# A change to a kernel

A Trainium2 kernel in raw Bass for eight cores. Each change is traced through the code before it is run; then its result is given, and at the end why.

## The inputs

The reference program's inputs, by name, type and shape, before any split over the cores:

~~~text
x: float32 [1, 96, 512, 512]
L0_conv_qkv_w: float32 [288, 96]
L0_conv_qkv_b: float32 [288]
L0_conv_dw_w: float32 [288, 1, 3, 3]
L0_conv_dw_b: float32 [288]
L0_conv_proj_w: float32 [96, 96]
L0_conv_proj_b: float32 [96]
L0_conv_temperature: float32 [6, 1, 1]
L0_conv_rel_bias_table: float32 [225, 6]
L0_ffn_W1: float32 [384, 96]
L0_ffn_b1: float32 [384]
L0_ffn_W2: float32 [96, 384]
L0_ffn_b2: float32 [96]
~~~

## The kernel

This version passes the check below. Parts that the changes do not touch are left out, as marked.

~~~python
import concourse.bass as bass
from concourse import mybir
from contextlib import ExitStack
FP32, FP16, FP8 = mybir.dt.float32, mybir.dt.float16, mybir.dt.float8e5
ALU, ACT, AX = mybir.AluOpType, mybir.ActivationFunctionType, mybir.AxisListType
CORES = 8
WS = 8
NP = WS * WS
NW = 8
PX = NW * NP
NQ = PX // 128
STEPS = (0, -1, 1)
XB = 4
CB = 2
OB = 2
def qkv_row_order(C, PC):
    rows = [range(0, C), range(2 * C, 2 * C + PC), range(C, 2 * C), range(2 * C + PC, 2 * C + 2 * PC),
            range(2 * C + 2 * PC, 3 * C)]
    return [i for r in rows for i in r]
def metaformer_block_kernel(nc, x_chan, x_pix, conv_rows, dw_taps, matrices, rel_table, out):
    N, C = x_chan.shape[0], x_chan.shape[1]
    HEADS = rel_table.shape[0]
    HD = C // HEADS
    PAIRS = HEADS // 2
    PC = 2 * HD
    KA = C + 1
    CONV = 3 * C
    WIDE = 2 * 128
    DY = 3 * CONV
    E = 128 - C
    KR = 3 * E + 6
    MT = (matrices.shape[1] - 128 - NW // 2 * PC - 7 - NP - C) // (1 + 128 + C)
    HID = MT * 128
    SIDE = 2 * WS - 1
    REL_RUN = (WS - 1) * SIDE + WS
    TILE_M = [C + PC, C + PC, PC]
    ctx = ExitStack()
    with ctx:
        ctx.enter_context(nc.allow_non_contiguous_dma(reason="small weights and the bias table"))
        def sb(name, shape, dt=FP32):
            return ctx.enter_context(nc.sbuf_tensor(name, shape, dt))
        def sem(name):
            return ctx.enter_context(nc.semaphore(name))
# ... lines 44 to 49 left out
        ident = part(128, 128)
        head_mask = part(C, NW // 2 * PC)
        row_parity, col_parity = part(C, 2), part(128, 2)
# ... lines 53 to 90 left out
        xa = sb("xa", [128, 2, PX], FP16)
        xb = sb("xb", [128, 2, PX], FP16)
        xr = sb("xr", [KR, 2, PX], FP16)
        qv_sb = sb("qv_sb", [C + PC, XB, PX])
        kv_sb = sb("kv_sb", [C + PC, XB, PX])
        v2_sb = sb("v2_sb", [NW // 2 * PC, XB, 2 * NP])
        qk_sq = sb("qk_sq", [C, 2, PX])
        qk_ss = sb("qk_ss", [C, 2, NW])
        qk_cl = sb("qk_cl", [C, 2, NW])
# ... lines 100 to 106 left out
        kx = sb("kx", [C, 2, NW, 2, NP])
        qT = sb("qT", [128, NW // 2, C])
        kT = sb("kT", [128, NW // 2, C])
        p_sp = sb("p_sp", [128, 2, PAIRS, NW // 2, 2, NP])
        z_sp = sb("z_sp", [128, PAIRS, NW // 2, 2])
        rz_sp = sb("rz_sp", [128, PAIRS, NW // 2, 2])
        vz = sb("vz", [128, NW // 2, 2, C])
        g_ch = sb("g_ch", [C, NW, PC])
        gm_ch = sb("gm_ch", [C, NW])
        gs_ch = sb("gs_ch", [C, NW, PC])
        e_ch = sb("e_ch", [C, NW, PC])
        z_ch = sb("z_ch", [C, NW])
        rz_ch = sb("rz_ch", [C, NW])
        a_ch = sb("a_ch", [C, NW, PC])
        aT_ch = sb("aT_ch", [C, 2, NW, PC])
        u_sb = sb("u_sb", [C, PX])
        att_sb = sb("att_sb", [C, PX])
        x1 = sb("x1", [C, 2, PX])
        x2q = sb("x2q", [C, PX], FP8)
        h16 = sb("h16", [128, MT, PX], FP16)
        hb16 = sb("hb16", [128, MT, PX], FP16)
        hq = sb("hq", [128, MT, PX], FP8)
        f16 = sb("f16", [C, PX], FP16)
        fb16 = sb("fb16", [C, PX], FP16)
        o_sb = sb("o_sb", [C, OB, PX])
        conv_ps = [ctx.enter_context(nc.psum_tensor(f"conv_ps{j}", [128, PX], FP32)) for j in range(3)]
        turn_ps = ctx.enter_context(nc.psum_tensor("turn_ps", [128, 2, 512], FP32))
        wide_ps = ctx.enter_context(nc.psum_tensor("wide_ps", [128, 3, 512], FP32))
# ... lines 135 to 142 left out
        s_o = [sem(f"s_o{i}") for i in range(OB)]
        s_thirds = [sem(f"s_thirds{i}") for i in range(2)]
        s_kx = [sem(f"s_kx{i}") for i in range(2)]
        names = ("cva cvb cvc qv kv v2 qsq ksq qss kss qkcl qkln qky qkta qktb qkr qn kn "
                 "tq tk qT kT sp p_sp z_sp rz_sp gps g_ch gm_ch gs_ch "
                 "e_ch z_ch rz_ch a_ch aT_ch vps vz ups u_sb attps att_sb yps x1 x2ps x2q hps h16 hb16 hq fps f16 "
                 "fb16 out xps1 xh_hi xh_lo xT2 xs2").split()
        names += "st1 st2 mv1 mv2 lnvar lnlog lny lnta lntb lnr lnnb xn1 xn2".split()
        done = {n: sem("s_" + n) for n in names}
        def after(eng, name, unit, per=1):
            if 0 <= unit < N:
                eng.wait_ge(done[name], (unit + 1) * per)
        def after_latest(eng, *steps):
            for step in steps:
                if 0 <= step[1] < N:
                    return after(eng, *step)
        def live(unit):
            return 0 <= unit < N
        LAG = 5
        def after_set(eng, name, u):
            eng.wait_ge(done[name], u + 1)
        def sides(u):
            return slice(0 if live(u) else 1, 2 if live(u - LAG) else 1)
        PARTS = [STEPS[i] + 1 for i in range(3)]
        UPPER_MOVES = 2
        MOVES = 8
        BIAS_MOVES = 3
        THIRDS = 5
        PARTED = HEADS
        def parted(eng, unit):
            if 0 <= unit < N:
                eng.wait_ge(s_kx[unit % 2], 16 * PARTED * (unit // 2 + 1))
        ROW = WS * 2
        def by_pair(ap):
            return ap.rearrange("p (i r m) -> p i r m", r=WS, m=ROW)
        def unpaired(ap):
            return ap.rearrange("p (i n h) -> p i h n", n=NP, h=2)
        def by_half(ap):
            return ap.rearrange("p (i h n) -> p i h n", n=NP, h=2)
        def per_window(ap):
            return ap.rearrange("p (w n) -> p w n", n=NP)
        SLOTS = range(-5, N - 3)
        LAST_SLOTS = range(N - 3, N + 2)
        def units(t):
            return t + 5, t + 4, t + 3, t + 2, t + 1, t, t - 1
        def last_units(t):
            return *units(t)[3:], (t - 2 if t > LAST_SLOTS[0] else -1)
        FILLS = 6
        PREPS = 6
        TURNS = 6
        block = ctx.enter_context(nc.Block())
        @block.sync
        def _(sp):
# ... lines 196 to 199 left out
            def load_chan(u):
                if live(u):
                    after(sp, "x1", u - CB)
                    sp.dma_start(xc[:, u % CB, :], x_chan[u]).then_inc(s_xc[u % CB], 16)
            def part_heads(n):
                after(sp, "kn", n)
                after(sp, "sp", n - 2, PAIRS)
                for h in range(HEADS):
                    rows_h = slice(h * HD, (h + 1) * HD)
                    sp.dma_start(kx[rows_h, n % 2, :, h % 2, :], per_window(kn[rows_h, :])).then_inc(s_kx[n % 2], 16)
            def move_thirds(a):
                after(sp, "xh_hi", a)
                side = a % 2
                sp.dma_start(xa[C:128, side, :], xa[E:2 * E, side, :]).then_inc(s_thirds[side], 16)
                sp.dma_start(xb[C:128, side, :], xa[0:E, side, :]).then_inc(s_thirds[side], 16)
                for dy in STEPS:
                    r0, r1 = max(0, -dy), WS - max(0, dy)
                    sp.dma_start(by_pair(xr[(dy + 1) * E:(dy + 2) * E, side, :])[:, :, r0:r1, :],
                                 by_pair(xa[2 * E:C, side, :])[:, :, r0 + dy:r1 + dy, :]).then_inc(s_thirds[side], 16)
# ... lines 219 to 243 left out
            for t in SLOTS:
                b, a, c, n, s, m, g = units(t)
                if live(n):
                    part_heads(n)
                if live(a):
                    move_thirds(a)
                load_chan(m + CB)
# ... lines 251 to 255 left out
            for t in LAST_SLOTS:
                n, s, m, g, f = last_units(t)
                if live(n):
                    part_heads(n)
                load_chan(m + CB)
                if live(f):
                    after(sp, "out", f)
# ... lines 263 to 266 left out
        def _(act):
# ... lines 268 to 279 left out
            for i, dy in enumerate(PARTS):
                act.wait_ge(s_fold, i + 1)
                nc.scalar.activation(fold_hi[:, dy, :], folded[:, dy, :], ACT.Copy).then_inc(s_hi, 1)
            def evacuate(u, j, dst, name, sq_name, sum_name):
                nc.scalar.activation(by_half(dst[:, u % XB, :]), unpaired(conv_ps[j][:, :]), ACT.Copy,
                                     scale=unscale[:, j:j + 1]).then_inc(done[name], 1)
                after(act, sum_name, u - 1)
                nc.scalar.activation(qk_sq[:, j, :], conv_ps[j][0:C, :], ACT.Square,
                                     scale=unscale[0:C, j:j + 1]).then_inc(done[sq_name], 1)
            def evacuate_v2(c):
                after(act, "cvc", c)
                nc.scalar.activation(v2_sb[:, c % XB, :].rearrange("p (h n) -> p h n", h=2),
                                     conv_ps[2][:, 0:2 * NP].rearrange("p (n h) -> p h n", h=2), ACT.Copy,
                                     scale=unscale[:, 2:3]).then_inc(done["v2"], 1)
            def spatial_exp(s, r):
                act.wait_ge(done["sp"], s * PAIRS + r + 1)
                nc.scalar.activation(p_sp[:, s % 2, r, :, :, :].rearrange("p w a n -> p (w a n)"), wide_ps[:, r, :],
                                     ACT.Exp).then_inc(done["p_sp"], 1)
            def weighted_v(m):
                after(act, "ups", m)
                nc.scalar.activation(u_sb[:, :].rearrange("p (w h n) -> p h w n", h=2, n=NP),
                                     wide_ps[0:C, 0:2, 0:PX // 2].rearrange("p h (w n) -> p h w n", n=NP),
                                     ACT.Copy).then_inc(done["u_sb"], 1)
            def guess_norms(n):
                after(act, "qkcl", n)
                nc.scalar.activation(qk_ln[:, :, :], qk_cl[:, :, :], ACT.Ln).then_inc(done["qkln"], 1)
                after(act, "qkln", n)
                nc.scalar.activation(qk_y[:, :, :], qk_ln[:, :, :], ACT.Exp, scale=-0.5)\
                  .then_inc(done["qky"], 1)
            def spatial_exps(s):
                after(act, "ups", s - 2)
                after(act, "z_sp", s - 2)
                for r in range(PAIRS):
                    spatial_exp(s, r)
            def channel_exp(s):
                after(act, "gs_ch", s)
                nc.scalar.activation(e_ch[:, :, :], gs_ch[:, :, :], ACT.Exp).then_inc(done["e_ch"], 1)
            def attended(m):
                after(act, "attps", m)
                nc.scalar.activation(att_sb[:, :], wide_ps[0:C, 1, :], ACT.Copy).then_inc(done["att_sb"], 1)
            def eight_bits(g, bank):
                after(act, "x2ps", g)
                nc.scalar.activation(x2q[:, :], conv_ps[bank][0:C, :], ACT.Copy, saturate=False)\
                  .then_inc(done["x2q"], 1)
            def hidden_sums(g):
                after(act, "hps", g)
                nc.scalar.activation(h16[:, :, :], wide_ps[:, :, :], ACT.Copy).then_inc(done["h16"], 1)
            def turned_qk(n):
                after(act, "tq", n)
                nc.scalar.activation(qT[:, :, :].rearrange("p a c -> p (a c)"), turn_ps[:, 0, 0:NQ * C],
                                     ACT.Copy).then_inc(done["qT"], 1)
                after(act, "tk", n)
                nc.scalar.activation(kT[:, :, :].rearrange("p a c -> p (a c)"), turn_ps[:, 1, 0:NQ * C],
                                     ACT.Copy).then_inc(done["kT"], 1)
            def hidden_bits(g):
                after(act, "hb16", g, MT)
                nc.scalar.activation(hq[:, :, :], hb16[:, :, :], ACT.Copy, saturate=False)\
                  .then_inc(done["hq"], 1)
            def attended_pixels(m):
                after(act, "xT2", m)
                nc.scalar.activation(x1_pix[:, :, :].rearrange("p j c -> p (j c)"), conv_ps[2][:, 0:NQ * C],
                                     ACT.Copy).then_inc(done["xs2"], 1)
            def network_sums(g, bank):
                after(act, "fps", g)
                after(act, "fb16", g - 1)
                nc.scalar.activation(f16[:, :], bank[0:C, :], ACT.Copy).then_inc(done["f16"], 1)
            for t in SLOTS:
# ... lines 347 to 354 left out
                if live(m):
                    weighted_v(m)
                if live(s):
                    spatial_exps(s)
                if live(s):
                    channel_exp(s)
                if live(a):
                    after(act, "xps1", a)
                    nc.scalar.activation(xa[0:C, a % 2, :], conv_ps[1][0:C, :], ACT.Copy)\
# ... lines 364 to 366 left out
                    for dy in range(3):
                        act.dma_start(conv_r[3 * E + 3 + dy:3 * E + 4 + dy, :], fold_lo[C:KA, dy, :])\
                           .then_inc(s_bias, 16)
                if live(m):
                    attended(m)
                if live(g):
                    eight_bits(g, 2)
                if live(g):
                    hidden_sums(g)
                if live(n):
                    turned_qk(n)
                if live(g):
                    hidden_bits(g)
                if live(m):
                    attended_pixels(m)
                if live(c):
                    after(act, "cva", c)
                    evacuate(c, 0, qv_sb, "qv", "qsq", "qss")
                if live(g):
                    network_sums(g, wide_ps[:, 2, :])
                if b > 0 and (live(b) or live(m)):
                    guess(b)
# ... lines 389 to 418 left out
        def _(dve):
# ... lines 420 to 445 left out
            def statistics(i, u, src):
                for j in range(NQ):
                    nc.vector.bn_stats(ln_st[:, i - 1, j, :], src(j)).then_inc(done[f"st{i}"], 1)
                after(dve, f"st{i}", u, NQ)
                for j in range(NQ):
                    nc.vector.bn_aggr(ln_mv[:, i - 1, j, :], ln_st[:, i - 1, j, :]).then_inc(done[f"mv{i}"], 1)
# ... lines 452 to 484 left out
            def refine_norms(u, step):
                if step == 0:
                    after(dve, "qky", u)
                    nc.vector.scalar_tensor_tensor(qk_ta[:, :, :], qk_y[:, :, :], -0.5, qk_y[:, :, :],
                                                   ALU.mult, ALU.mult).then_inc(done["qkta"], 1)
                if step == 1:
                    after(dve, "qkta", u)
                    nc.vector.tensor_tensor(qk_tb[:, :, :], qk_ta[:, :, :], qk_cl[:, :, :], ALU.mult)\
                      .then_inc(done["qktb"], 1)
                if step == 2:
                    after(dve, "qktb", u)
                    nc.vector.scalar_tensor_tensor(qk_r[:, :, :], qk_tb[:, :, :], 1.5, qk_y[:, :, :],
                                                   ALU.add, ALU.mult).then_inc(done["qkr"], 1)
            def unit_norm(n, j, dst, src, name):
                nc.vector.tensor_tensor(per_window(dst), per_window(src[0:C, n % XB, :]),
                                        qk_r[:, j, :].unsqueeze(2).to_broadcast([C, NW, NP]),
                                        ALU.mult).then_inc(done[name], 1)
            def fold(i, dy):
                def tiles(ap):
                    return ((ap[:, 0:3 * WIDE], 0, WIDE), (ap[:, 3 * WIDE:DY], WIDE, CONV))
                for (dst, o0, o1), (taps, _, _) in zip(tiles(folded[:, dy, :]), tiles(dw_all[:, dy, :])):
                    last = nc.vector.tensor_tensor(
                        dst.rearrange("p (k o) -> p k o", k=3),
                        wT[:, o0:o1].unsqueeze(1).to_broadcast([KA, 3, o1 - o0]),
                        taps.rearrange("p (k o) -> p k o", k=3), ALU.mult)
                if i == 0:
                    last.then_inc(s_middle, 1)
                    dve.wait_ge(s_middle, 1)
                    for dst, o0, o1 in tiles(folded[:, dy, :]):
                        centre = dst[:, o1 - o0:2 * (o1 - o0)]
                        last = nc.vector.tensor_tensor(centre, centre, turn_ps[0:KA, 1, o0:o1], ALU.add)
                last.then_inc(s_fold, 1)
# ... lines 517 to 571 left out
            def scale_scores(s):
                after(dve, "gps", s)
                nc.vector.scalar_tensor_tensor(
                    g_ch[:, :, :].rearrange("p (h w) c -> p h (w c)", h=2), turn_ps[0:C, :, 0:NW // 2 * PC],
                    temp_col, head_mask.unsqueeze(1).to_broadcast([C, 2, NW // 2 * PC]),
                    ALU.mult, ALU.add).then_inc(done["g_ch"], 1)
            def channel_max(s):
                after(dve, "g_ch", s)
                nc.vector.tensor_reduce(gm_ch[:, :], g_ch[:, :, :], AX.X, ALU.max).then_inc(done["gm_ch"], 1)
            def norm_q(n):
                after(dve, "sp", n - 2, PAIRS)
                after(dve, "tq", n - 2)
                after(dve, "qkr", n)
                unit_norm(n, 0, qn[:, n % 2, :], qv_sb, "qn")
            def norm_k(n):
                after(dve, "tk", n - 1)
                parted(dve, n - 1)
                unit_norm(n, 1, kn[:, :], kv_sb, "kn")
            def shift_scores(s):
                after(dve, "gm_ch", s)
                nc.vector.tensor_tensor(gs_ch[:, :, :], g_ch[:, :, :],
                                        gm_ch[:, :].unsqueeze(2).to_broadcast([C, NW, PC]),
                                        ALU.subtract).then_inc(done["gs_ch"], 1)
            def channel_sums(s):
                after(dve, "e_ch", s)
                nc.vector.tensor_reduce(z_ch[:, :], e_ch[:, :, :], AX.X, ALU.add).then_inc(done["z_ch"], 1)
# ... lines 598 to 600 left out
            def channel_weights(s):
                after(dve, "rz_ch", s)
                nc.vector.tensor_tensor(a_ch[:, :, :], e_ch[:, :, :],
                                        rz_ch[:, :].unsqueeze(2).to_broadcast([C, NW, PC]),
                                        ALU.mult).then_inc(done["a_ch"], 1)
# ... lines 606 to 616 left out
            def spatial_sums(s):
                after(dve, "p_sp", s, PAIRS)
                nc.vector.tensor_reduce(z_sp[:, :, :, :].rearrange("p r w a -> p (r w a)"),
                                        p_sp[:, s % 2, :, :, :, :].rearrange("p r w a n -> p (r w a) n"), AX.X, ALU.add)\
                  .then_inc(done["z_sp"], 1)
            def turn_weights(s):
                after(dve, "a_ch", s)
                nc.vector.transpose(aT_ch[:, s % 2, :, :].rearrange("p w c -> p (w c)"),
                                    a_ch[:, :, :].rearrange("p w d -> p (w d)")).then_inc(done["aT_ch"], 1)
            def spatial_inverse(s):
                after(dve, "z_sp", s)
                nc.vector.reciprocal(rz_sp[:, :, :, :], z_sp[:, :, :, :]).then_inc(done["rz_sp"], 1)
            def statistics_2(m):
                after(dve, "xs2", m)
                statistics(2, m, lambda j: x1_pix[:, j, :])
            def divide_v(s):
                after(dve, "rz_sp", s)
                after(dve, "vps", s)
                turned = turn_ps[:, 0, 0:NQ * C].rearrange("p (w r a d) -> p w r a d", r=PAIRS, a=2, d=HD)
                for par in range(2):
                    nc.vector.tensor_tensor(
                        vz[:, :, par, :].rearrange("p w (r a d) -> p w r a d", a=2, d=HD)[:, :, :, par, :],
                        turned[:, :, :, par, :],
                        rz_sp[:, :, :, par].rearrange("p r w -> p w r").unsqueeze(3)
                        .to_broadcast([128, NW // 2, PAIRS, HD]), ALU.mult).then_inc(done["vz"], 1)
            def network_bias(g):
                after(dve, "f16", g)
                after(dve, "out", g - 1)
                nc.vector.tensor_scalar(fb16[:, :], f16[:, :], b2_f[:, 0:1], None, ALU.add)\
                  .then_inc(done["fb16"], 1)
            for t in SLOTS:
# ... lines 648 to 652 left out
                if a > 0 and (live(a) or live(g)):
                    for step in range(4):
                        refine(a, step)
                if live(s):
                    scale_scores(s)
                if live(n):
                    refine_norms(n, 0)
                    refine_norms(n, 1)
                if live(n):
                    refine_norms(n, 2)
                if live(s):
                    channel_max(s)
                if live(n):
                    norm_q(n)
                if live(s):
                    shift_scores(s)
                if live(n):
                    norm_k(n)
                if live(b):
                    dve.wait_ge(s_xp[b % XB], 16 * (b // XB + 1))
                    statistics(1, b, lambda j: xp[:, b % XB, j, :])
                if live(s):
# ... lines 675 to 679 left out
                                            ALU.subtract).then_inc(done["xh_lo"], 1)
                if live(s):
                    channel_weights(s)
                if live(m):
                    add_input(m)
                if live(g):
                    hidden_bias(g)
                if live(s):
                    spatial_sums(s)
                    turn_weights(s)
                setup_between(b, s)
                if live(s):
# ... lines 692 to 700 left out
            for t in LAST_SLOTS:
# ... lines 702 to 719 left out
                    norm_k(n)
                if live(f):
                    network_bias(f)
                if live(s):
                    shift_scores(s)
                    channel_sums(s)
                if live(s):
# ... lines 727 to 742 left out
        @block.gpsimd
        def _(pool):
            fills = ((b_scaled[:, :, :], 0.0), (eps[:, 0, :], 1e-6), (eps[:, 1, :], 1e-5),
                     (xr[0:3 * E, :, :], 0.0), (kx[:, :, :, :, :], 0.0), (vz[:, :, :, :], 0.0))
            for i, (dst, value) in enumerate(fills):
                nc.gpsimd.memset(dst, value).then_inc(s_fill, 1)
                pool.wait_ge(s_fill, i + 1)
            def normalise(i, u, src):
# ... lines 751 to 779 left out
        def _(pe):
# ... lines 781 to 788 left out
            def conv(c, j, first, last):
                def cols(dx):
                    return slice((dx + 1) * WIDE + j * 128, (dx + 1) * WIDE + (j + 1) * 128)
                for k in range(first, last + 1):
                    dy, dx = (STEPS[k // 3], STEPS[k % 3]) if k < 9 else (0, STEPS[k - 9])
                    r0, r1, c0, c1 = max(0, -dy), WS - max(0, dy), max(0, -dx), WS - max(0, dx)
                    def grid(ap, dr, dc):
                        return by_pair(ap)[:, :, r0 + dr:r1 + dr, (c0 + dc) * 2:(c1 + dc) * 2]
                    dst = grid(conv_ps[j][:, :], 0, 0)
                    def shifted(x):
                        return grid(x[:, c % 2, :], dy, dx)
                    if k < 9:
                        mm(dst, conv_a[:, dy + 1, cols(dx)], shifted(xa), start=(k == 0), stop=False)
                        mm(dst, conv_b[:, dy + 1, cols(dx)], shifted(xb), start=False, stop=False)
                    else:
                        step = mm(dst, conv_r[:, cols(dx)], shifted(xr), start=False, stop=(k == 11))
                if last == 11:
                    step.then_inc(done[("cva", "cvb")[j]], 1)
            def conv2(c):
                for k in range(12):
                    dy, dx = (STEPS[k // 3], STEPS[k % 3]) if k < 9 else (0, STEPS[k - 9])
                    r0, r1, c0, c1 = max(0, -dy), WS - max(0, dy), max(0, -dx), WS - max(0, dx)
                    cols = slice(3 * WIDE + (dx + 1) * PC, 3 * WIDE + (dx + 2) * PC)
                    if k < 9:
                        both = ((conv_a[:, dy + 1, cols], xa), (conv_b[:, dy + 1, cols], xb))
                    else:
                        both = ((conv_r[:, cols], xr),)
                    for w, x in both:
                        for i in range(NW // 2):
                            def grid(ap, dr, dc):
                                rows = ap.rearrange("p (r m) -> p r m", m=ROW)
                                return rows[:, r0 + dr:r1 + dr, (c0 + dc) * 2:(c1 + dc) * 2]
                            last = mm(grid(conv_ps[2][i * PC:(i + 1) * PC, 0:2 * NP], 0, 0), w,
                                      grid(x[:, c % 2, i * 2 * NP:(i + 1) * 2 * NP], dy, dx),
                                      start=(k == 0 and x is xa), stop=(k == 11))
                last.then_inc(done["cvc"], 1)
            def to_pixels(dst, src):
                for j in range(NQ):
                    last = nc.tensor.transpose(dst[:, j * C:(j + 1) * C], src[:, j * 128:(j + 1) * 128],
                                               ident[0:C, 0:C])
                return last
            def to_channels(dst, src):
                for j in range(NQ):
                    last = nc.tensor.transpose(dst[:, j * 128:(j + 1) * 128], src[:, j, :], ident)
                return last
            def scores(s):
                for w in range(NW):
                    half, col = w % 2 * NP, w // 2 * 2 * NP
                    for r in range(PAIRS):
                        ch = slice(r * PC, (r + 1) * PC)
                        last = mm(wide_ps[half:half + NP, r, col:col + 2 * NP], qn[ch, s % 2, w * NP:(w + 1) * NP],
                                  kx[ch, s % 2, w, :, :].rearrange("p a n -> p (a n)"),
                                  start=False, stop=(w >= NW - 2))
                        if w == NW - 1:
                            last.then_inc(done["sp"], 1)
            def biases(s):
                if s == 0:
                    pe.wait_ge(s_rel16, 1)
                for r in range(PAIRS):
                    mm(wide_ps[:, r, :].rearrange("p (w n) -> p w n", n=2 * NP),
                       fold16[:, :, :].rearrange("p h n -> p (h n)"),
                       rel_both[:, 2 * r:2 * r + 2, :].rearrange("p a n -> p (a n)").unsqueeze(1)
                       .to_broadcast([128, NW // 2, 2 * NP]), start=True, stop=False)
            def weigh_v(m):
                after(pe, "vz", m, 2)
                after_latest(pe, ("h16", m - 2), ("p_sp", m, PAIRS))
                for w in range(NW // 2):
                    for par in range(2):
                        for r in range(PAIRS):
                            for h in range(2):
                                px = slice(h * NP, (h + 1) * NP)
                                last = mm(wide_ps[r * PC:(r + 1) * PC, h, w * NP:(w + 1) * NP],
                                          vz[px, w, par, r * PC:(r + 1) * PC], p_sp[px, m % 2, r, w, par, :],
                                          start=(par == 0), stop=(par == 1))
                last.then_inc(done["ups"], 1)
            def channel_scores(s):
                after_latest(pe, ("qsq", s + 1), ("kT", s))
                for i in range(NW // 2):
                    for h in range(2):
                        p = slice(h * NP, (h + 1) * NP)
                        for r in range(PAIRS):
                            ch = slice(r * PC, (r + 1) * PC)
                            last = mm(turn_ps[ch, h, i * PC:(i + 1) * PC], qT[p, i, ch], kT[p, i, ch],
                                      start=True, stop=True)
                last.then_inc(done["gps"], 1)
            def spatial_scores(s):
                after(pe, "u_sb", s - 1)
                biases(s)
                parted(pe, s)
                after(pe, "qn", s)
                scores(s)
            def weigh_channels(m):
                after_latest(pe, ("p_sp", m + 1, PAIRS), ("u_sb", m))
                for w in range(NW):
                    for r in range(PAIRS):
                        ch = slice(r * PC, (r + 1) * PC)
                        last = mm(wide_ps[ch, 1, w * NP:(w + 1) * NP],
                                  aT_ch[ch, m % 2, w % 2 * (NW // 2) + w // 2, :],
                                  u_sb[ch, w * NP:(w + 1) * NP], start=True, stop=True)
                last.then_inc(done["attps"], 1)
            def turn_normalised(g, bank):
                if not live(g + 5):
                    after(pe, "xn2", g, NQ)
                after(pe, "v2", g + 4)
                if bank == 1:
                    after(pe, "ksq", g + 3)
                to_channels(conv_ps[bank][0:C, :], xn[1]).then_inc(done["x2ps"], 1)
            def hidden_layer(g):
                after(pe, "x2q", g)
                if g == 0:
                    pe.wait_ge(s_ffn, 2)
                for j in range(MT):
                    last = mm(wide_ps[:, j, :], w1T[:, j * 128:(j + 1) * 128], x2q[:, :], start=True, stop=True)
                last.then_inc(done["hps"], 1)
            def project(m):
                if not live(m - 1) or not live(m + 3):
                    after(pe, "att_sb", m)
                    after(pe, "v2", m + 3)
                mm(conv_ps[2][0:C, :], projT, att_sb[:, :], start=True, stop=True).then_inc(done["yps"], 1)
            def turn_qk(n):
                after(pe, "kn", n)
                to_pixels(turn_ps[:, 0, :], qn[:, n % 2, :]).then_inc(done["tq"], 1)
                to_pixels(turn_ps[:, 1, :], kn).then_inc(done["tk"], 1)
            def turn_attended(m):
                after(pe, "x1", m)
                to_pixels(conv_ps[2], x1[:, m % 2, :]).then_inc(done["xT2"], 1)
            def output_layer(g, bank):
                after(pe, "hq", g)
                for j in range(MT):
                    last = mm(bank[0:C, :], w2T[:, j * C:(j + 1) * C], hq[:, j, :],
                              start=(j == 0), stop=(j == MT - 1))
                last.then_inc(done["fps"], 1)
            def turn_v(s):
                after(pe, "kT", s + 1)
                if not live(s + 1):
                    after(pe, "g_ch", s)
                after(pe, "qv", s)
                after(pe, "kv", s)
                after(pe, "v2", s)
                turned = turn_ps[:, 0, 0:NQ * C].rearrange("p (i c) -> p i c", c=C)
                for i in range(NW // 2):
                    for j, src in enumerate((qv_sb, kv_sb)):
                        nc.tensor.transpose(turned[:, i, j * PC:(j + 1) * PC],
                                            src[C:C + PC, s % XB, i * 2 * NP:(i + 1) * 2 * NP],
                                            ident[C:C + PC, C:C + PC])
                nc.tensor.transpose(turned[:, :, 2 * PC:C], v2_sb[:, s % XB, :], ident).then_inc(done["vps"], 1)
            for t in SLOTS:
                b, a, c, n, s, m, g = units(t)
                if live(c):
# ... lines 938 to 944 left out
                    after(pe, "xs2", g)
                    conv2(c)
                    after(pe, "qsq", n)
                    conv(c, 0, 0, 0)
                if live(m):
                    weigh_v(m)
                if live(s):
                    channel_scores(s)
                if live(c):
                    conv(c, 0, 1, 2)
                if live(s):
                    spatial_scores(s)
                if live(c):
                    conv(c, 0, 3, 6)
                if live(a):
                    after(pe, "xn1", a, NQ)
                    after(pe, "ksq", n)
                    to_channels(conv_ps[1][0:C, :], xn[0]).then_inc(done["xps1"], 1)
                if live(m):
                    weigh_channels(m)
                if live(g):
                    turn_normalised(g, 2)
                if live(c):
                    conv(c, 0, 7, 11)
                if live(g):
                    hidden_layer(g)
                if live(m):
                    project(m)
                if live(n):
                    turn_qk(n)
                if live(a):
                    after(pe, "xh_lo", a)
                if live(c):
                    conv(c, 1, 0, 4)
                if live(m):
                    turn_attended(m)
                if live(c):
                    conv(c, 1, 5, 7)
                if live(g):
                    output_layer(g, wide_ps[:, 2, :])
                if live(s):
                    turn_v(s)
                if live(c):
                    conv(c, 1, 8, 11)
            for t in LAST_SLOTS:
                n, s, m, g, f = last_units(t)
                if live(m):
# ... lines 992 to 1011 left out
def kernel(x, L0_conv_qkv_w, L0_conv_qkv_b, L0_conv_dw_w, L0_conv_dw_b, L0_conv_proj_w, L0_conv_proj_b,
# ... lines 1013 to 1016 left out
    _, C, H, Wd = x.shape
# ... lines 1018 to 1058 left out
    args = [nc.dram_tensor(n, a.shape, mybir.dt.from_np(a.dtype), kind="ExternalInput").ap()
            for n, a in per_core[0].items()]
    args.append(nc.dram_tensor("out_0", per_core[0]["x_chan"].shape, FP32, kind="ExternalOutput").ap())
# ... lines 1062 to 1067 left out
~~~

## The check

Each version is built for the chip and then run in the instruction-level simulator with its race detector on. The run must end, and the outputs must be finite and agree with the reference within bounds. A version can fail by a data race, a semaphore race, a deadlock, NaN or inf, wrong values, a read of memory that it has not written, or a refusal by the build. The simulator fills memory that was never written with NaN and refuses most reads of bytes that still belong to an earlier tile.

## Change 1, to the kernel above

~~~diff
--- before.py
+++ after.py
@@ -91,9 +91,10 @@
         xa = sb("xa", [128, 2, PX], FP16)
         xb = sb("xb", [128, 2, PX], FP16)
         xr = sb("xr", [KR, 2, PX], FP16)
-        qv_sb = sb("qv_sb", [C + PC, XB, PX])
-        kv_sb = sb("kv_sb", [C + PC, XB, PX])
-        v2_sb = sb("v2_sb", [NW // 2 * PC, XB, 2 * NP])
+        qv_sb = sb("qv_sb", [C + PC, 2, PX])
+        kv_sb = sb("kv_sb", [C + PC, 2, PX])
+        v2_sb = sb("v2_sb", [NW // 2 * PC, 2, 2 * NP])
+        v_sb = sb("v_sb", [C, 2, PX])
         qk_sq = sb("qk_sq", [C, 2, PX])
         qk_ss = sb("qk_ss", [C, 2, NW])
         qk_cl = sb("qk_cl", [C, 2, NW])
@@ -109,8 +110,8 @@
         kT = sb("kT", [128, NW // 2, C])
         p_sp = sb("p_sp", [128, 2, PAIRS, NW // 2, 2, NP])
         z_sp = sb("z_sp", [128, PAIRS, NW // 2, 2])
-        rz_sp = sb("rz_sp", [128, PAIRS, NW // 2, 2])
-        vz = sb("vz", [128, NW // 2, 2, C])
+        rz_sp = sb("rz_sp", [128, NW // 2, PAIRS, 2])
+        vn = sb("vn", [128, NW // 2, C])
         g_ch = sb("g_ch", [C, NW, PC])
         gm_ch = sb("gm_ch", [C, NW])
         gs_ch = sb("gs_ch", [C, NW, PC])
@@ -118,7 +119,7 @@
         z_ch = sb("z_ch", [C, NW])
         rz_ch = sb("rz_ch", [C, NW])
         a_ch = sb("a_ch", [C, NW, PC])
-        aT_ch = sb("aT_ch", [C, 2, NW, PC])
+        aT_ch = sb("aT_ch", [C, 2, NW, C])
         u_sb = sb("u_sb", [C, PX])
         att_sb = sb("att_sb", [C, PX])
         x1 = sb("x1", [C, 2, PX])
@@ -143,9 +144,10 @@
         s_o = [sem(f"s_o{i}") for i in range(OB)]
         s_thirds = [sem(f"s_thirds{i}") for i in range(2)]
         s_kx = [sem(f"s_kx{i}") for i in range(2)]
+        s_v = [sem(f"s_v{i}") for i in range(2)]
         names = ("cva cvb cvc qv kv v2 qsq ksq qss kss qkcl qkln qky qkta qktb qkr qn kn "
                  "tq tk qT kT sp p_sp z_sp rz_sp gps g_ch gm_ch gs_ch "
-                 "e_ch z_ch rz_ch a_ch aT_ch vps vz ups u_sb attps att_sb yps x1 x2ps x2q hps h16 hb16 hq fps f16 "
+                 "e_ch z_ch rz_ch a_ch aT_ch vps vn ups u0 u1 attps att_sb yps x1 x2ps x2q hps h16 hb16 hq fps f16 "
                  "fb16 out xps1 xh_hi xh_lo xT2 xs2").split()
         names += "st1 st2 mv1 mv2 lnvar lnlog lny lnta lntb lnr lnnb xn1 xn2".split()
         done = {n: sem("s_" + n) for n in names}
@@ -172,11 +174,17 @@
         def parted(eng, unit):
             if 0 <= unit < N:
                 eng.wait_ge(s_kx[unit % 2], 16 * PARTED * (unit // 2 + 1))
+        V_PARTS = 2 + NW // 2
+        def gathered(eng, unit):
+            if 0 <= unit < N:
+                eng.wait_ge(s_v[unit % 2], 16 * V_PARTS * (unit // 2 + 1))
         ROW = WS * 2
         def by_pair(ap):
             return ap.rearrange("p (i r m) -> p i r m", r=WS, m=ROW)
         def unpaired(ap):
             return ap.rearrange("p (i n h) -> p i h n", n=NP, h=2)
+        def both_heads():
+            return wide_ps[0:C, 0:2, :].rearrange("p h (i a n) -> p (h i) a n", a=2, n=NP)
         def by_half(ap):
             return ap.rearrange("p (i h n) -> p i h n", n=NP, h=2)
         def per_window(ap):
@@ -207,6 +215,17 @@
                 for h in range(HEADS):
                     rows_h = slice(h * HD, (h + 1) * HD)
                     sp.dma_start(kx[rows_h, n % 2, :, h % 2, :], per_window(kn[rows_h, :])).then_inc(s_kx[n % 2], 16)
+            def gather_v(n):
+                after(sp, "qv", n)
+                after(sp, "v2", n)
+                after(sp, "kv", n)
+                after(sp, "vps", n - 2)
+                side = n % 2
+                sp.dma_start(v_sb[0:PC, side, :], qv_sb[C:C + PC, side, :]).then_inc(s_v[side], 16)
+                for i in range(NW // 2):
+                    sp.dma_start(v_sb[2 * PC:C, side, i * 2 * NP:(i + 1) * 2 * NP],
+                                 v2_sb[i * PC:(i + 1) * PC, side, :]).then_inc(s_v[side], 16)
+                sp.dma_start(v_sb[PC:2 * PC, side, :], kv_sb[C:C + PC, side, :]).then_inc(s_v[side], 16)
             def move_thirds(a):
                 after(sp, "xh_hi", a)
                 side = a % 2
@@ -244,6 +263,7 @@
             for t in SLOTS:
                 b, a, c, n, s, m, g = units(t)
                 if live(n):
+                    gather_v(n)
                     part_heads(n)
                 if live(a):
                     move_thirds(a)
@@ -256,6 +276,7 @@
             for t in LAST_SLOTS:
                 n, s, m, g, f = last_units(t)
                 if live(n):
+                    gather_v(n)
                     part_heads(n)
                 load_chan(m + CB)
                 if live(f):
@@ -281,14 +302,16 @@
                 act.wait_ge(s_fold, i + 1)
                 nc.scalar.activation(fold_hi[:, dy, :], folded[:, dy, :], ACT.Copy).then_inc(s_hi, 1)
             def evacuate(u, j, dst, name, sq_name, sum_name):
-                nc.scalar.activation(by_half(dst[:, u % XB, :]), unpaired(conv_ps[j][:, :]), ACT.Copy,
+                gathered(act, u - 2)
+                nc.scalar.activation(by_half(dst[:, u % 2, :]), unpaired(conv_ps[j][:, :]), ACT.Copy,
                                      scale=unscale[:, j:j + 1]).then_inc(done[name], 1)
                 after(act, sum_name, u - 1)
                 nc.scalar.activation(qk_sq[:, j, :], conv_ps[j][0:C, :], ACT.Square,
                                      scale=unscale[0:C, j:j + 1]).then_inc(done[sq_name], 1)
             def evacuate_v2(c):
                 after(act, "cvc", c)
-                nc.scalar.activation(v2_sb[:, c % XB, :].rearrange("p (h n) -> p h n", h=2),
+                gathered(act, c - 2)
+                nc.scalar.activation(v2_sb[:, c % 2, :].rearrange("p (h n) -> p h n", h=2),
                                      conv_ps[2][:, 0:2 * NP].rearrange("p (n h) -> p h n", h=2), ACT.Copy,
                                      scale=unscale[:, 2:3]).then_inc(done["v2"], 1)
             def spatial_exp(s, r):
@@ -297,9 +320,8 @@
                                      ACT.Exp).then_inc(done["p_sp"], 1)
             def weighted_v(m):
                 after(act, "ups", m)
-                nc.scalar.activation(u_sb[:, :].rearrange("p (w h n) -> p h w n", h=2, n=NP),
-                                     wide_ps[0:C, 0:2, 0:PX // 2].rearrange("p h (w n) -> p h w n", n=NP),
-                                     ACT.Copy).then_inc(done["u_sb"], 1)
+                nc.scalar.activation(per_window(u_sb), both_heads()[:, :, 0, :], ACT.Copy, scale=row_parity[:, 0:1])\
+                   .then_inc(done["u0"], 1)
             def guess_norms(n):
                 after(act, "qkcl", n)
                 nc.scalar.activation(qk_ln[:, :, :], qk_cl[:, :, :], ACT.Ln).then_inc(done["qkln"], 1)
@@ -355,9 +377,9 @@
                 if live(m):
                     weighted_v(m)
                 if live(s):
+                    channel_exp(s)
+                if live(s):
                     spatial_exps(s)
-                if live(s):
-                    channel_exp(s)
                 if live(a):
                     after(act, "xps1", a)
                     nc.scalar.activation(xa[0:C, a % 2, :], conv_ps[1][0:C, :], ACT.Copy)\
@@ -367,21 +389,21 @@
                     for dy in range(3):
                         act.dma_start(conv_r[3 * E + 3 + dy:3 * E + 4 + dy, :], fold_lo[C:KA, dy, :])\
                            .then_inc(s_bias, 16)
+                if live(g):
+                    eight_bits(g, 2)
                 if live(m):
                     attended(m)
-                if live(g):
-                    eight_bits(g, 2)
+                if live(n):
+                    turned_qk(n)
                 if live(g):
                     hidden_sums(g)
-                if live(n):
-                    turned_qk(n)
-                if live(g):
-                    hidden_bits(g)
-                if live(m):
-                    attended_pixels(m)
                 if live(c):
                     after(act, "cva", c)
                     evacuate(c, 0, qv_sb, "qv", "qsq", "qss")
+                if live(m):
+                    attended_pixels(m)
+                if live(g):
+                    hidden_bits(g)
                 if live(g):
                     network_sums(g, wide_ps[:, 2, :])
                 if b > 0 and (live(b) or live(m)):
@@ -496,7 +518,7 @@
                     nc.vector.scalar_tensor_tensor(qk_r[:, :, :], qk_tb[:, :, :], 1.5, qk_y[:, :, :],
                                                    ALU.add, ALU.mult).then_inc(done["qkr"], 1)
             def unit_norm(n, j, dst, src, name):
-                nc.vector.tensor_tensor(per_window(dst), per_window(src[0:C, n % XB, :]),
+                nc.vector.tensor_tensor(per_window(dst), per_window(src[0:C, n % 2, :]),
                                         qk_r[:, j, :].unsqueeze(2).to_broadcast([C, NW, NP]),
                                         ALU.mult).then_inc(done[name], 1)
             def fold(i, dy):
@@ -621,24 +643,28 @@
                   .then_inc(done["z_sp"], 1)
             def turn_weights(s):
                 after(dve, "a_ch", s)
-                nc.vector.transpose(aT_ch[:, s % 2, :, :].rearrange("p w c -> p (w c)"),
-                                    a_ch[:, :, :].rearrange("p w d -> p (w d)")).then_inc(done["aT_ch"], 1)
+                for r in range(PAIRS):
+                    ch = slice(r * PC, (r + 1) * PC)
+                    nc.vector.transpose(aT_ch[ch, s % 2, :, ch], a_ch[ch, :, :]).then_inc(done["aT_ch"], 1)
             def spatial_inverse(s):
                 after(dve, "z_sp", s)
-                nc.vector.reciprocal(rz_sp[:, :, :, :], z_sp[:, :, :, :]).then_inc(done["rz_sp"], 1)
+                nc.vector.reciprocal(rz_sp[:, :, :, :], z_sp[:, :, :, :].rearrange("p r w a -> p w r a"))\
+                  .then_inc(done["rz_sp"], 1)
             def statistics_2(m):
                 after(dve, "xs2", m)
                 statistics(2, m, lambda j: x1_pix[:, j, :])
             def divide_v(s):
                 after(dve, "rz_sp", s)
                 after(dve, "vps", s)
-                turned = turn_ps[:, 0, 0:NQ * C].rearrange("p (w r a d) -> p w r a d", r=PAIRS, a=2, d=HD)
-                for par in range(2):
-                    nc.vector.tensor_tensor(
-                        vz[:, :, par, :].rearrange("p w (r a d) -> p w r a d", a=2, d=HD)[:, :, :, par, :],
-                        turned[:, :, :, par, :],
-                        rz_sp[:, :, :, par].rearrange("p r w -> p w r").unsqueeze(3)
-                        .to_broadcast([128, NW // 2, PAIRS, HD]), ALU.mult).then_inc(done["vz"], 1)
+                nc.vector.tensor_tensor(
+                    vn[:, :, :].rearrange("p w (h d) -> p (w h) d", d=HD),
+                    turn_ps[:, 0, 0:NQ * C].rearrange("p (h d) -> p h d", d=HD),
+                    rz_sp[:, :, :, :].rearrange("p w r a -> p (w r a)").unsqueeze(2)
+                    .to_broadcast([128, NW // 2 * HEADS, HD]), ALU.mult).then_inc(done["vn"], 1)
+            def second_heads(m):
+                after(dve, "u0", m)
+                nc.vector.scalar_tensor_tensor(per_window(u_sb), both_heads()[:, :, 1, :], row_parity[:, 1:2],
+                                               per_window(u_sb), ALU.mult, ALU.add).then_inc(done["u1"], 1)
             def network_bias(g):
                 after(dve, "f16", g)
                 after(dve, "out", g - 1)
@@ -653,21 +679,18 @@
                 if a > 0 and (live(a) or live(g)):
                     for step in range(4):
                         refine(a, step)
-                if live(s):
-                    scale_scores(s)
                 if live(n):
                     refine_norms(n, 0)
                     refine_norms(n, 1)
-                if live(n):
                     refine_norms(n, 2)
-                if live(s):
+                    norm_q(n)
+                    norm_k(n)
+                if live(m):
+                    second_heads(m)
+                if live(s):
+                    scale_scores(s)
                     channel_max(s)
-                if live(n):
-                    norm_q(n)
-                if live(s):
                     shift_scores(s)
-                if live(n):
-                    norm_k(n)
                 if live(b):
                     dve.wait_ge(s_xp[b % XB], 16 * (b // XB + 1))
                     statistics(1, b, lambda j: xp[:, b % XB, j, :])
@@ -720,6 +743,8 @@
                     norm_k(n)
                 if live(f):
                     network_bias(f)
+                if live(m):
+                    second_heads(m)
                 if live(s):
                     shift_scores(s)
                     channel_sums(s)
@@ -743,7 +768,7 @@
         @block.gpsimd
         def _(pool):
             fills = ((b_scaled[:, :, :], 0.0), (eps[:, 0, :], 1e-6), (eps[:, 1, :], 1e-5),
-                     (xr[0:3 * E, :, :], 0.0), (kx[:, :, :, :, :], 0.0), (vz[:, :, :, :], 0.0))
+                     (xr[0:3 * E, :, :], 0.0), (kx[:, :, :, :, :], 0.0), (aT_ch[:, :, :, :], 0.0))
             for i, (dst, value) in enumerate(fills):
                 nc.gpsimd.memset(dst, value).then_inc(s_fill, 1)
                 pool.wait_ge(s_fill, i + 1)
@@ -850,16 +875,16 @@
                        rel_both[:, 2 * r:2 * r + 2, :].rearrange("p a n -> p (a n)").unsqueeze(1)
                        .to_broadcast([128, NW // 2, 2 * NP]), start=True, stop=False)
             def weigh_v(m):
-                after(pe, "vz", m, 2)
+                after(pe, "vn", m)
                 after_latest(pe, ("h16", m - 2), ("p_sp", m, PAIRS))
                 for w in range(NW // 2):
-                    for par in range(2):
-                        for r in range(PAIRS):
-                            for h in range(2):
-                                px = slice(h * NP, (h + 1) * NP)
-                                last = mm(wide_ps[r * PC:(r + 1) * PC, h, w * NP:(w + 1) * NP],
-                                          vz[px, w, par, r * PC:(r + 1) * PC], p_sp[px, m % 2, r, w, par, :],
-                                          start=(par == 0), stop=(par == 1))
+                    for r in range(PAIRS):
+                        for h in range(2):
+                            px = slice(h * NP, (h + 1) * NP)
+                            last = mm(wide_ps[r * PC:(r + 1) * PC, h, w * 2 * NP:(w + 1) * 2 * NP],
+                                      vn[px, w, r * PC:(r + 1) * PC],
+                                      p_sp[px, m % 2, r, w, :, :].rearrange("p a n -> p (a n)"),
+                                      start=True, stop=True)
                 last.then_inc(done["ups"], 1)
             def channel_scores(s):
                 after_latest(pe, ("qsq", s + 1), ("kT", s))
@@ -872,19 +897,20 @@
                                       start=True, stop=True)
                 last.then_inc(done["gps"], 1)
             def spatial_scores(s):
-                after(pe, "u_sb", s - 1)
+                after(pe, "u1", s - 1)
                 biases(s)
                 parted(pe, s)
                 after(pe, "qn", s)
                 scores(s)
             def weigh_channels(m):
-                after_latest(pe, ("p_sp", m + 1, PAIRS), ("u_sb", m))
-                for w in range(NW):
-                    for r in range(PAIRS):
-                        ch = slice(r * PC, (r + 1) * PC)
-                        last = mm(wide_ps[ch, 1, w * NP:(w + 1) * NP],
-                                  aT_ch[ch, m % 2, w % 2 * (NW // 2) + w // 2, :],
-                                  u_sb[ch, w * NP:(w + 1) * NP], start=True, stop=True)
+                if live(m + 1):
+                    pe.wait_ge(done["p_sp"], (m + 1) * PAIRS + 2)
+                after(pe, "u1", m)
+                after(pe, "aT_ch", m, PAIRS)
+                for i in range(NW):
+                    w = i % (NW // 2) * 2 + i // (NW // 2)
+                    last = mm(wide_ps[0:C, 1, w * NP:(w + 1) * NP], aT_ch[:, m % 2, i, :],
+                              u_sb[:, i * NP:(i + 1) * NP], start=True, stop=True)
                 last.then_inc(done["attps"], 1)
             def turn_normalised(g, bank):
                 if not live(g + 5):
@@ -895,6 +921,7 @@
                 to_channels(conv_ps[bank][0:C, :], xn[1]).then_inc(done["x2ps"], 1)
             def hidden_layer(g):
                 after(pe, "x2q", g)
+                after(pe, "att_sb", g + 1)
                 if g == 0:
                     pe.wait_ge(s_ffn, 2)
                 for j in range(MT):
@@ -922,16 +949,8 @@
                 after(pe, "kT", s + 1)
                 if not live(s + 1):
                     after(pe, "g_ch", s)
-                after(pe, "qv", s)
-                after(pe, "kv", s)
-                after(pe, "v2", s)
-                turned = turn_ps[:, 0, 0:NQ * C].rearrange("p (i c) -> p i c", c=C)
-                for i in range(NW // 2):
-                    for j, src in enumerate((qv_sb, kv_sb)):
-                        nc.tensor.transpose(turned[:, i, j * PC:(j + 1) * PC],
-                                            src[C:C + PC, s % XB, i * 2 * NP:(i + 1) * 2 * NP],
-                                            ident[C:C + PC, C:C + PC])
-                nc.tensor.transpose(turned[:, :, 2 * PC:C], v2_sb[:, s % XB, :], ident).then_inc(done["vps"], 1)
+                gathered(pe, s)
+                to_pixels(turn_ps[:, 0, :], v_sb[:, s % 2, :]).then_inc(done["vps"], 1)
             for t in SLOTS:
                 b, a, c, n, s, m, g = units(t)
                 if live(c):
@@ -945,47 +964,45 @@
                     after(pe, "xs2", g)
                     conv2(c)
                     after(pe, "qsq", n)
-                    conv(c, 0, 0, 0)
+                    conv(c, 0, 0, 4)
                 if live(m):
                     weigh_v(m)
                 if live(s):
                     channel_scores(s)
                 if live(c):
-                    conv(c, 0, 1, 2)
+                    conv(c, 0, 5, 8)
                 if live(s):
                     spatial_scores(s)
                 if live(c):
-                    conv(c, 0, 3, 6)
+                    conv(c, 0, 9, 11)
                 if live(a):
                     after(pe, "xn1", a, NQ)
                     after(pe, "ksq", n)
                     to_channels(conv_ps[1][0:C, :], xn[0]).then_inc(done["xps1"], 1)
+                if live(g):
+                    turn_normalised(g, 2)
                 if live(m):
                     weigh_channels(m)
-                if live(g):
-                    turn_normalised(g, 2)
-                if live(c):
-                    conv(c, 0, 7, 11)
+                if live(n):
+                    turn_qk(n)
                 if live(g):
                     hidden_layer(g)
                 if live(m):
                     project(m)
-                if live(n):
-                    turn_qk(n)
                 if live(a):
                     after(pe, "xh_lo", a)
                 if live(c):
-                    conv(c, 1, 0, 4)
+                    conv(c, 1, 0, 2)
                 if live(m):
                     turn_attended(m)
                 if live(c):
-                    conv(c, 1, 5, 7)
+                    conv(c, 1, 3, 8)
+                if live(s):
+                    turn_v(s)
                 if live(g):
                     output_layer(g, wide_ps[:, 2, :])
-                if live(s):
-                    turn_v(s)
                 if live(c):
-                    conv(c, 1, 8, 11)
+                    conv(c, 1, 9, 11)
             for t in LAST_SLOTS:
                 n, s, m, g, f = last_units(t)
                 if live(m):
~~~

### Trace

1. Hunks in order.
 - Buffers: `qv_sb`, `kv_sb`, `v2_sb` go from XB=4 to 2 sides. `v_sb` is new, `rz_sp` is reordered, `vz` becomes `vn`, and `aT_ch` widens to C columns.
 - Semaphores: `s_v[2]`, `vn`, `u0`, `u1`; helpers `gathered` (V_PARTS=6) and `both_heads`.
 - SP: `gather_v(n)` before `part_heads(n)` in both loops.
 - ACT: evacuations wait `gathered(u-2)`. `weighted_v` writes the a=0 half scaled by `row_parity`. `channel_exp` precedes `spatial_exps`, `eight_bits` precedes `attended`, and `turned_qk` and `evacuate` are moved.
 - DVE: `unit_norm` index %2, three transposes, one `divide_v`, new `second_heads`. `norm_q` and `norm_k` now precede `scale_scores`.
 - Pool: zero fill of `aT_ch` instead of `vz`.
 - PE: `weigh_v`, `weigh_channels`, `hidden_layer`, `turn_v` rewritten; conv splits and the order of calls changed.

2. Shapes. `TILE_M`, the 32-row blocks and `wide_ps` with three banks fit C=96, PC=32, HD=16, PAIRS=3, E=32, MT=3. Per partition, `qv_sb` and `kv_sb` each shrink 8192 to 4096 bytes, `v2_sb` 2048 to 1024, and `vz` 3072 to `vn` 1536. `v_sb` adds 4096 and `aT_ch` grows from 2048 to 6144. The net is a decrease, so space is no issue.

3. Can two sides be overwritten too early? At slot t, `evacuate(c=t+3, 0)` overwrites unit t+1. The DMA reads are covered by `gathered(act, u - 2)`. The DVE read in `norm_q(t+1)` is covered because ACT has already run `turned_qk(t+2)`, whose `tq` follows `after(pe, "kn", n)`, and `norm_k(t+2)` follows `norm_q(t+1)`. `kv_sb` of unit t is read by `norm_k(t)`, and `tq(t+1)` in the previous ACT slot covers it. `v2_sb` is read only by the gather. This closes.

4. `s_v` counts: 1 + 4 + 1 DMAs is 6, so unit 0 reaches 96, unit 2 reaches 192, unit 4 reaches 288. Can unit 2's increments help a wait for 96? `gather_v(2)` waits `qv(2)`, `v2(2)`, `kv(2)`, each incremented by ACT only after its own `gathered(0)`, and `vps(0)`, which follows `gathered(pe, 0)`. The waits all precede the next increments. No semaphore race is seen here.

5. Does `gather_v` close a cycle? In slot t it needs `kv(t+2)` and `vps(t)`. `vps(t)` is PE slot t-1, needing the gather of unit t from SP slot t-2. ACT's wait for unit t+1 needs SP slot t-1. Every dependency points to an earlier slot. The exact place of `evacuate(n, 1, ...)` is left out. No cycle appears in the printed lines.

6. Values of the attention product. `weigh_v` writes 128 columns per window pair, (a n), into bank h. `both_heads` merges h (step 512) and i (step 128, count 4), a regular step, so `u_sb` block i is h*4+pair. ACT writes the a=0 part times parity column 0, then DVE adds a=1 times column 1. `weigh_channels` uses w = i%4*2 + i//4, which maps h*4+pair to 2*pair+h. `aT_ch` index i matches the (h w) order of `a_ch`. The off-diagonal blocks are zero from the fill. The contents of `row_parity` come from `part`, which is left out. The mapping is consistent.

7. Operands. `second_heads` has one PSUM tensor input, one SBUF tensor input and an SBUF scalar, all starting at partition 0; the Trainium skill's VectorE limit is one PSUM tensor. Each DVE transpose is built of 32x32 blocks within one quadrant. In `weigh_v`, row tiles h=0 and h=1 write different banks, so the PSUM collision rule between row tiles is not broken. Each group is a single start/stop matmul on its own columns, so clearing bits loses no sum. Who waits for the `aT_ch` fill is not printed, as it was for `vz`.

8. `wide_ps` handover: `second_heads(m)` reads banks 0 and 1 after `u0`; `biases(m+1)` waits `u1(m)`. `weigh_channels` waits two exps of unit m+1 and writes bank 1 only, while the third exp uses bank 2. `hidden_layer` writes all three after `x2q(g)` and `att_sb(m)`, and ACT runs `attended(m)` after all three exps. `project(m)` lost the implication that `x2q` carries `att_sb`; the new line `after(pe, "att_sb", g + 1)` in `hidden_layer` gives it back. Closed.

9. `turn_ps` handover. The per-unit writers are `channel_scores(s)`, `turn_qk(n)`, `turn_v(s)`. The per-unit readers are `scale_scores(s)` on DVE, `turned_qk(n)` on ACT, `divide_v(s)` on DVE. `channel_scores(s)` follows `weigh_v(m)`, which waits `vn(m)`, and it waits `qsq(s+1)`, which ACT increments after `kT(s)`. `turn_v(s)` waits `kT(s+1)`; in ACT order in `SLOTS` that follows `channel_exp(s)`, hence `gs_ch(s)`. Both are closed.

10. `turn_qk(n)` overwrites both banks that `scale_scores(s)` reads, `turn_ps[0:C, :, 0:NW // 2 * PC]`. Its own wait is `after(pe, "kn", n)`. Before the change DVE ran `scale_scores(s)` ahead of `norm_k(n)`, so `kn(n)` proved the read finished. Now DVE runs `norm_q(n)`, `norm_k(n)`, `second_heads(m)`, and only then `scale_scores(s)`, so `kn(n)` says nothing. Is there another guard?

11. Middle trip, t=3: s=4, m=3, n=5. PE runs `weigh_channels(3)` before `turn_qk(5)` and waits `p_sp >= 4*3+2 = 14`. ACT now runs `channel_exp(4)` before `spatial_exps(4)`, and `channel_exp` waits `gs_ch(4)`, which DVE produces after `scale_scores(4)`. The read is ordered before the write. This guard exists only if m is live.

12. Trip t=-1: b=4, a=3, c=2, n=1, s=0, m=-1, g=-2. PE runs `conv2(2)`, part of `conv(2,0,...)`, `channel_scores(0)` into `turn_ps`, `spatial_scores(0)`, then `to_channels` of unit 3, with `weigh_channels` skipped, and next `turn_qk(1)`. The waits after `channel_scores(0)` are:
 - `s_rel16`: were it raised by DVE after `scale_scores(0)` in `setup_between`, that call sits behind `spatial_sums(0)`, which needs `p_sp(0)` and so `biases(0)`. It must come earlier.
 - `parted(0)` and `qn(0)`: from slot -2.
 - `xn1(3)`: needs the normalisation values of unit 3, whose `refine` stands at the front of DVE slot -1, ahead of `scale_scores(0)`. Pool's loop is left out, but the input chain shown does not need the scores.
 - `ksq(1)`: the evacuation of a convolution, not tied to the scores.
 - `kn(1)`: DVE before `scale_scores(0)`.
 None follows the read. `after(pe, "xh_lo", a)` would come after it on DVE, but it stands behind `turn_qk` on PE.

13. So at t=-1 the DVE read of `g` scores for unit 0 and the PE transposes of `qn`, `kn` of unit 1 into the same bytes and banks of `turn_ps` have no order. `turn_ps[:, 0, 0:384]` covers columns 0:128. PE may start as soon as `kn(1)` fires, just when DVE moves on to the read. The Trainium skill treats PE writing and VectorE reading one bank and quadrant together as a collision, and lost scores would also follow.

14. Remaining places: `vn` is rewritten only after `vps(s)`, which PE issues after `weigh_v(m)`. `u_sb` is rewritten after `ups(m+1)`, behind `weigh_channels(m)`. The final slots are mostly left out, and their printed DVE lines keep `norm_k` separate from `scale_scores`, whose place is unseen.

15. Weighing: buffers, counts and window mapping hold up. One certain missing edge remains in the printed lines, the first `turn_qk` that follows a `channel_scores`, at slot -1. The guard through `p_sp` is absent there because m is not live. Unless an unprinted Pool wait happens to supply it, the forecast is a data race on `turn_ps`, met before any output is compared.

Verdict before the run: it fails with a data race (chance of passing: 21 in 100).

### Result

The version failed with a data race.

~~~text
PsumBankConflict: PSUM bank conflict (core 0): PE WRITE(turn_ps) and the earlier DVE READ(turn_ps) both use PSUM bank 3, partitions 0-31, and nothing orders them: the earlier instruction is DVE instruction #127 and engine PE is only synchronized with DVE instructions through #126.
Prior Instruction I-5540 : DVE TensorScalarPtr out=[dt.float32@g_ch_set:[[256, 96], [1, 256]]] in=[dt.float32@turn_ps_set:[[1024, 96], [512, 2], [1, 128]], dt.float32@mats_set+325:[[1098, 96], [1, 1]], dt.float32@mats_set+128:[[1098, 96], [0, 2], [1, 128]]] op0=AluOpType.mult reverse0=False op1=AluOpType.add reverse1=False apply_transpose=False is_tensor_scalar_addr=False is_scalar_tensor_tensor=True is_tensor_tensor_scan=False negate_second_output=False  update:S[s_g_ch]++1
Current Instruction I-12592 :  PE Matmult out=[dt.float32@turn_ps_set:[[1024, 128], [1, 96]]] in=[dt.float32@mats_set:[[1098, 96], [1, 96]], dt.float32@qn_set+512:[[1024, 96], [1, 128]]] start_tensor_calc=True stop_tensor_calc=True is_transpose=True tile_size=(128, 128) tile_position=(0, 0) 
~~~

## Trying a fix

Steps 10 to 13 found this fault. The earlier instruction, DVE #127, is `scale_scores` updating `s_g_ch`. The current one, PE I-12592, is the first transpose of `turn_qk`, reading `qn_set+512`, side 1: unit 1. PE is synchronized through #126 only. `turn_qk` must wait for `g_ch(s)`.

~~~diff
--- before.py
+++ after.py
@@ -985,4 +985,5 @@
                     weigh_channels(m)
                 if live(n):
+                    after(pe, "g_ch", s)
                     turn_qk(n)
                 if live(g):
~~~

`g_ch(s)` proves that the read of both banks has ended, also at slot -1; for s = -1 nothing is waited for. The wait closes no cycle: DVE needs `gps(s)`, `tk(n - 1)` and `u0(m)`, all fed by PE work issued earlier. Later full trips already had this order through `p_sp`. The unprinted last slots and the unprinted wait for the `aT_ch` fill remain a risk, as would any fault the first one hid. Chance of passing: 77 in 100.

The patched version passed the check.

The run confirms that waiting for `g_ch(s)` before the call of `turn_qk(n)` in `SLOTS` removes the race and closes no cycle; the patched version was not run on a chip. The patch cures the fault, and every line of the change stays. It gives up only the unsafe overlap at slot -1; in the trips with m live the guard through `p_sp` already gave this order. Calls in `LAST_SLOTS` are untouched.

## Why change 1 failed

Two engines that use one PSUM bank and quadrant need an order between them; the Trainium skill's PSUM page gives this rule. Before the change the order came from DVE's strict FIFO: `scale_scores(s)` ran before `norm_k(n)`, so `kn(n)` also proved the read finished. The fault would be real on a chip: the page gives a collision error and wrong data on overlap, and an early transpose would destroy the scores (not run).

The trace in hindsight. Steps 10 to 12 decided it and hold: the lost proof in `kn(n)`, the substitute guard in a middle trip, and its absence at t=-1. The failing run also settles the doubt about the unprinted Pool loop and `s_rel16`: neither supplies the order. Step 5 rested on the left-out place of the second evacuation, and step 6 on `part`. Step 5 also says too much when it lets every dependency point to an earlier slot: if ACT evacuates unit n in slot t, as the call named there implies, `kv(t+2)` is made in the same slot as the gather that waits for it. Of the gathers, that evacuation waits only for that of unit t, from an earlier slot, so this closes no cycle. The patched version passed with both as they are, and no second fault showed.

To carry over. When instructions on one engine are reordered, list every semaphore that another engine used as proof that an earlier read or write had finished, and test the substitute guard in the pipeline's first and last slots too, where some `live(...)` calls are skipped.
